# A change to a kernel

A Trainium2 kernel in raw Bass for eight cores. Each change is traced through the code before it is run; then its result is given, and at the end why.

## The inputs

The reference program's inputs, by name, type and shape, before any split over the cores:

~~~text
x: float32 [2, 256, 512]
ctx_4096: float32 [2, 512, 512]
L0_xattn_x1_scale: float32 [1]
L0_xattn_x1_zp: float32 [1]
L0_xattn_x2_scale: float32 [1]
L0_xattn_x2_zp: float32 [1]
L0_ffn_gate_w: float32 [1376, 512]
L0_ffn_up_w: float32 [1376, 512]
L0_ffn_down_w: float32 [512, 1376]
L0_ffn_gate_scale: float32 []
L0_ffn_up_scale: float32 []
L0_ffn_down_scale: float32 []
L1_xattn_Wq: float32 [512, 4096]
L1_xattn_Wk: float32 [512, 512]
L1_xattn_Wv: float32 [512, 512]
L1_xattn_Wo: float32 [4096, 512]
L1_ffn_gate_w: float32 [512, 8]
L1_ffn_expert_w: float32 [8, 512, 512]
L2_xattn_Wq: float32 [512, 4096]
L2_xattn_Wk: float32 [512, 1024]
L2_xattn_Wv: float32 [512, 1024]
L2_xattn_Wo: float32 [4096, 512]
L2_xattn_q_norm_w: float32 [128]
L2_xattn_k_norm_w: float32 [128]
L2_ffn_w1: int32 [5504, 64]
L2_ffn_s1: float32 [11008]
L2_ffn_w2: int32 [5504, 64]
L2_ffn_s2: float32 [11008]
L2_ffn_w3: int32 [5504, 64]
L2_ffn_s3: float32 [11008]
L3_xattn_Wq: float32 [512, 512]
L3_xattn_bq: float32 [512]
L3_xattn_Wk: float32 [512, 512]
L3_xattn_bk: float32 [512]
L3_ffn_router_weight: float32 [64, 512]
L3_ffn_router_bias: float32 [64]
L3_ffn_expert_bias: float32 [64, 512]
~~~

## The kernel

This version passes the check below. Parts that the changes do not touch are left out, as marked.

~~~python
from collections import Counter
from contextlib import ExitStack
import concourse.bass as bass
from concourse import mybir
F32 = mybir.dt.float32
F32R = mybir.dt.float32r
BF16 = mybir.dt.bfloat16
I32 = mybir.dt.int32
ALU = mybir.AluOpType
ACT = mybir.ActivationFunctionType
AX = mybir.AxisListType
CORES = 8
P = 128
B, SQ, D = 2, 256, 512
SC = 512
QUARTERS = CORES // B
OWN = SQ // QUARTERS
KT = D // P
TT = SQ // P
CT = SC // P
KV = SC + SQ
KVT = KV // P
HD = 128
HEADS = 32
KV_HEADS = {2: 4, 4: 8}
GROUPS = 8
PAIR = 2
INTER = 1376
IT = -(-INTER // P)
EXPERTS = 8
ROUTED = 64
GROUP = 64
HALF = GROUP // 2
HT = 12
ROUND = 1.5 * 2.0 ** 23
MID = 128.0
BIG = 3.0e38
MSB = (4, None, ALU.arith_shift_right)
LSB = (28, 28, ALU.logical_shift_left, ALU.arith_shift_right)
def tiles_of(block):
    return TT if block <= 4 else 1
def nibble_of(kind, column):
    return int((kind * HALF + column * INTER) % (2 * GROUP) >= GROUP)
def classes(kind, nibble):
    r = [x for x in range(4) if nibble_of(kind, x) == nibble]
    return slice(r[0], r[1] + 1, r[1] - r[0])
CHUNKS = [("w1", 0), ("w3", 0), ("w1", 1), ("w3", 1), ("w1", 2), ("w3", 2), *[("w2", k) for k in range(4)]]
BUFFERS = 3
SLOT = 2048
POOL_SHARE = {"w_gu": 0.75, "w_dn": 0, "w_o4": 1, "w_xk": 1}
def parts_of(n):
    return 3 if CHUNKS[n][0] == "w2" else 2
def scaled(n):
    return [("DM", n, i) for i in range(parts_of(n))]
def chunk_width(n):
    return 3 * D if CHUNKS[n][0] == "w2" else SLOT
def slot_of(load):
    return load[0]
def array_of(load):
    return load[1]
def width_of(load):
    return {"w_dn": D, "w_gu": SLOT // 2}.get(array_of(load), SLOT)
def piece(step):
    _, load, i, n = step
    size = width_of(load) // n
    share = POOL_SHARE.get(array_of(load), 0.625)
    return i * size, i * size + int(size * share), i * size + size
def lo_parts(step):
    lo, mid, hi = piece(step)
    return int(mid > lo) + int(mid < hi)
def split(load, n=1):
    return [(k, load, i, n) for i in range(n) for k in ("HI", "LO")]
def loaded(slot, array, row):
    load = (slot, array, row)
    return [("W", load), *split(load)]
def adds(step):
# ... lines 77 to 109 left out
    if k == "X":
        return {"exp": 1}
    if k == "R":
        return {"rinv": 1, "p_ready": 1}
    if k in ("T", "KT"):
        return {"t_full": 2, "t_done": 2, "hi": 2}
# ... lines 116 to 133 left out
    def __init__(self):
        self.value = Counter(g_done=2, t_done=2)
    def at(self, sem, more=0):
        return self.value[sem] + more
    def any(self, sem, more=0):
        return self.value[sem] + more > 0
    def even(self, sem, more=0):
        return (self.value[sem] + more) % 2
    def passed(self, step):
        self.value.update(adds(step))
def followed(block, jobs):
    out = []
    for tt in range(tiles_of(block)):
        out += [*jobs[tt], ("bn", block, tt)]
    return out + [("xn", block, tt) for tt in range(tiles_of(block))]
def turned(block):
    return [("xnT", tt) for tt in range(tiles_of(block))]
def start_steps():
    return [("start",), *followed(0, [[]] * TT), ("scale",), *[("xqT", tt) for tt in range(TT)], ("quantise",),
            *loaded("A", "w_gu", 0), ("sums",), *followed(1, [[("qmm", tt)] for tt in range(TT)]),
            ("W", ("dn0", "w_dn", 0)), ("W", ("B", "w_gu", 1))]
def ffn_steps():
    def gu(i):
        return [*loaded("AB"[i % 2], "w_gu", i)] if i < IT else []
    def dn(i):
        return [*loaded(f"dn{i % 2}", "w_dn", i)] if i < IT else []
# ... lines 160 to 170 left out
def attention1_steps():
    units = 8 * GROUPS
    per_kv = units // KV_HEADS[2]
    def brought(load, n):
        parts = split(load, n)
        return [[("W", load), *parts[0:2]], *[parts[i:i + 2] for i in range(2, 2 * n, 2)]]
# ... lines 177 to 180 left out
    for u in range(units - 2):
        j, r = divmod(u, 8)
        more = j + 1 < GROUPS
        out += [("S", u + 2), ("T", u), ("X", u + 2)]
        if r == 0 and j:
            out += [("PV", 2 * j - 1)]
        if r == 1 and j:
            out += [("Wo", 2)]
        if r == 2 and j:
            out += [("Wo", 3)]
        if r == 3 and more:
            out += [("q", j + 1, 0)]
        if u % per_kv in (per_kv - 6, per_kv - 4) and per_kv < u < units - per_kv:
            out += [("K", u // per_kv + 1, (u % per_kv - per_kv + 6) // 2)]
        if u == 0:
# ... lines 196 to 200 left out
        if r == 7:
            out += [("Wo", 1)]
        if r == 2 and j:
            pieces = brought(("B", "w_o2", j), 4)
        if r == 6 and j + 2 < GROUPS:
            pieces = brought(("A", "w_q2", j + 2), 4)
        if r == 6 and j + 2 == GROUPS:
            pieces = brought(("A", "w_ex", 0), 4)
        out += [*(pieces.pop(0) if pieces else []), ("R", u + 2)]
    return out + [("W", ("B", "w_ex", 1)), ("W", ("A", "w_ex", 2)), ("T", units - 2), ("Wo", 0), ("T", units - 1), ("Wo", 1), ("PV", 2 * GROUPS - 1),
                  *followed(3, [[("Wo", 2)], [("Wo", 3)]])]
def experts_steps():
    loads = [("AB"[e % 2], "w_ex", e) for e in range(EXPERTS)] + [("A", "w_v4", 0)]
    keys = ("C", "w_k4", 0)
    out = [("begin",), *turned(3), *split(loads[1], 2), *[("E", 0, tt) for tt in range(TT)], *[("gate", tt) for tt in range(TT)]]
    for e in range(EXPERTS - 1):
        out += [("W", loads[n]) for n in (e + 3,) if n < len(loads)]
        out += [("EX", e, tt) for tt in range(TT)] + split(loads[e + 2], 2)
        out += [("E", e + 1, tt) for tt in range(TT)]
        out += [*([("W", keys)] if e == 0 else []), *(split(keys, 4)[2 * e - 2:2 * e] if e else [])]
    return out + followed(4, [[("EX", EXPERTS - 1, tt)] for tt in range(TT)])
# ... lines 222 to 224 left out
    def queries(g):
        return ("B" if g == 0 else "A" if g % 2 else "Q", "w_q4", g)
    def of_queries(g):
        return [("W", queries(g))] if g < n_kv else []
    def of_output(g):
        return split(("B", "w_o4", g), 2)
    def weights(slot, array, g):
        return [("W", (slot, array, g))] if g < n_kv else []
    def of(k, g):
        return [(k, g)] if g < n_kv else []
    def fill(g):
        if g >= half:
            return []
        return [("KN", m, 1) for m in range(2 * g + 2, 2 * g + 4)] if g < 2 else [("V", m, 1) for m in range(3 * g - 6, 3 * g - 3)]
    def scores(g):
        return [[[(k, u)] if g < n_kv else [] for k in "SXR"] for u in (2 * g, 2 * g + 1)]
    second_k = ("C", "w_k4", 1)
    (s0, x0, r0), (s1, x1, r1) = scores(0)
    out = [("begin",), ("KN", 0, 0), ("W", queries(0)), ("KN", 1, 0), *turned(4),
           ("KN", 2, 0), ("KN", 3, 0), *[("V", m, 0) for m in range(CT)], *[("KN", m, 0) for m in range(CT, KVT)],
           ("W", queries(1)), ("W", second_k), ("QT", 0), ("W", ("B", "w_o4", 0)), ("KT", 0), ("V", CT, 0), *split(second_k, 2), ("W", ("C", "w_v4", 1)),
           ("V", CT + 1, 0), ("W", queries(2)),
           ("QN", 0), *s0, *s1, *x0, *r0, *x1, *r1,
           ("KN", 0, 1), ("KT", 1), ("KN", 1, 1), ("QT", 1), ("W", queries(3))]
    second = split(("C", "w_v4", 1), 2)
    plain = n_kv - 2
    for g in range(n_kv):
        (s0, x0, r0), (s1, x1, r1) = scores(g + 1)
        b = of_output(g) if g < plain else []
        keys = split(("C", "w_xk", 0), 2)
        brought = {half - 1: [("PK", 0), ("SC", 0), ("PK", 1), ("SC", 1)], half + 1: [("PK", 2), ("SC", 2), ("W", ("E", "w_o4", n_kv - 1)), ("PK", 3)],
                   half + 2: [("SC", 3), ("PK", 4)]}.get(g, [])
        if g == n_kv - 1:
            out += [("T", 2 * g), ("DM", 2, 0), ("Wp", g - 1), ("T", 2 * g + 1), ("DM", 2, 1), ("SC", 4), ("PK", 5), ("ck", 1),
                    ("PP", g), ("DS", 3), ("PK", 6), ("DM", 3, 0), ("ck", 2), ("DM", 3, 1), ("SC", 5), ("fold4",)]
            continue
        out += [("T", 2 * g), *of("QN", g + 1), *s0, ("T", 2 * g + 1), *s1, *x0, *x1, *(scaled(g - half - 1) if g > half else []), *r0, *r1,
                *([("Wo", g - 1)] if g else []), *of("KT", g + 2), *(second[2:] if g == 2 else []), *b, *([("W", ("B", "w_o4", g + 1))] if g < plain else []),
                *([("DS", g - half)] if g >= half else []),
                *of("QT", g + 2), *of_queries(g + 4), *(keys[2 * (g - half):2 * (g - half) + 2] if g >= half else []),
                *([("ck", 0)] if g == half + 2 else []),
                *([("W", ("C", "w_xk", 0))] if g == 2 else []), ("PV" if g < plain else "PP", g), *brought, *fill(g), *(second[0:2] if g == 1 else [])]
    return out + followed(5, [[]]) + [("ck", 3)]
def ffn2_steps():
    queries, rows = ("R", "w_xq", 0), ("Q", "ctx_rows", 0)
    def dequantised(n):
        return [("DS", n), *scaled(n)]
    out = [("begin",), ("xT", 5), *dequantised(4), ("SC", 6), ("PK", 7), *dequantised(5), ("SC", 7), ("PK", 8), ("GT", 0),
           *dequantised(6), ("SC", 8), ("PK", 9), *dequantised(7), ("SC", 9), ("GT", 1), ("W", queries), ("W", rows),
           *dequantised(8), *dequantised(9), ("GT", 2), *[("D2", kind) for kind in range(4)]]
    return out + followed(6, [[("fold",)]])
def cross_steps():
    return [("begin",), ("xT", 6), ("cq",), ("cs",), ("ct",), *followed(7, [[("cpv",)]])]
def router_steps():
    return [("begin",), ("xT", 7), ("rl",), ("choose",), ("rx",), ("rt",), ("rm",)]
def blocks_of_steps(blocks):
    return [start_steps(), ffn_steps(), attention1_steps(), experts_steps(), attention2_steps(), ffn2_steps(),
            cross_steps(), router_steps()][:blocks]
def build_program(nc, ins, out, blocks=8):
    ctx = ExitStack()
    with ctx:
        sems = {}
        def sem(name):
            if name not in sems:
                sems[name] = ctx.enter_context(nc.semaphore(name))
            return sems[name]
        def sb(scope, name, shape, dt=F32):
            return scope.enter_context(nc.sbuf_tensor(name, shape, dt))
        def pair(scope, name, shape):
            return (sb(scope, name + "_hi", shape, F32R), sb(scope, name + "_lo", shape, F32R))
        X = sb(ctx, "X", [P, TT, D])
        H = pair(ctx, "H", [P, KT, KV])
        raw = {s: sb(ctx, "raw_" + s, [P, SLOT]) for s in "AB"}
        w = {"B": pair(ctx, "w_B", [P, SLOT])}
        ident = sb(ctx, "ident", [P, P])
        both = sb(ctx, "both", [P, P])
        ones = sb(ctx, "ones", [P, 2])
        ones_bf = sb(ctx, "ones_bf", [P, P], BF16)
        neg_half = sb(ctx, "neg_half", [P, 8])
        small = sb(ctx, "small", [P, 7])
        moments = sb(ctx, "moments", [P, TT, 6])
        mean_var = sb(ctx, "mean_var", [P, TT, 2])
        var = sb(ctx, "var", [P, TT])
        rstd = sb(ctx, "rstd", [P, TT])
        qk_w = sb(ctx, "qk_w", [P, 3])
        eps = sb(ctx, "eps", [P, 1])
        bias_c = sb(ctx, "bias_c", [P, 2, KT])
        gate_raw = sb(ctx, "gate_raw", [P, KT, EXPERTS])
        gate_w = pair(ctx, "gate_w", [P, KT, EXPERTS])
        top = sb(ctx, "top", [P, 4])
        nbias = sb(ctx, "nbias", [P, 4])
        rsum = sb(ctx, "rsum", [P, 4])
        rinv = sb(ctx, "rinv", [P, 4])
        with ExitStack() as scope:
            for s in "AC":
                w[s] = pair(scope, "w_" + s, [P, SLOT])
        with ExitStack() as scope:
            raw["Q"] = sb(scope, "raw_Q", [P, SLOT])
            raw["R"] = sb(scope, "raw_R", [P, SLOT])
        with ExitStack() as scope:
            sb(scope, "under_ffn1", [P, 4 * SLOT])
            raw["C"] = sb(scope, "raw_C", [P, SLOT])
            xn = sb(scope, "xn", [P, TT, D])
            ctx_raw = sb(scope, "ctx_raw", [P, CT, D])
            ctxT_raw = sb(scope, "ctxT_raw", [P, KT, SC])
            ctx_q = sb(scope, "ctx_q", [P, CT, D], BF16)
            xq_T = sb(scope, "xq_T", [P, KT, TT * P], BF16)
            derived = sb(scope, "derived", [P, 8])
            cz = sb(scope, "cz", [P, D])
            row_bias = sb(scope, "row_bias", [P, TT])
            q_tmp = sb(scope, "q_tmp", [P, D])
            inner = [pair(scope, f"inner{i}", [P, TT * P]) for i in range(2)]
            gated = sb(scope, "gated", [P, TT * P])
            silu = sb(scope, "silu", [P, TT * P])
            for i in range(2):
                raw[f"dn{i}"] = sb(scope, f"raw_dn{i}", [P, D])
                w[f"dn{i}"] = pair(scope, f"w_dn{i}", [P, D])
        with ExitStack() as scope:
            sb(scope, "under_attention1", [P, 4 * SLOT])
            OX = pair(scope, "OX", [P, 2, PAIR * SQ])
            PT = [pair(scope, f"PT{i}", [P, KVT, PAIR * SQ]) for i in range(2)]
            VX = pair(scope, "VX", [P, KVT, D])
            KX = [pair(scope, f"KX{i}", [P, KV]) for i in range(2)]
            QX = pair(scope, "QX", [P, 2, PAIR * SQ])
            prob = [sb(scope, f"prob{i}", [P, KV]) for i in range(2)]
        with ExitStack() as scope:
            sb(scope, "under_experts", [P, 5 * SLOT + TT * D])
            WIDE = EXPERTS + 6
            padded = sb(scope, "padded", [P, TT, WIDE])
            top8 = sb(scope, "top8", [P, TT, 8])
            left = sb(scope, "left", [P, TT, WIDE])
            chosen = sb(scope, "chosen", [P, TT, EXPERTS])
            ntop = sb(scope, "ntop", [P, TT])
            e_exp = sb(scope, "e_exp", [P, TT, EXPERTS])
            e_sum = sb(scope, "e_sum", [P, TT])
            e_inv = sb(scope, "e_inv", [P, TT])
            e_w = sb(scope, "e_w", [P, TT, EXPERTS])
        OWN4 = 4 * OWN
        with ExitStack() as scope:
            sb(scope, "under_attention2", [P, 5 * SLOT])
            XO = sb(scope, "XO", [P, KT, OWN])
            sb(scope, "beside_XO", [P, KT, OWN])
            PT4 = pair(scope, "PT4", [P, KVT, OWN4])
            VX4_0 = pair(scope, "VX4_0", [P, KVT, D])
            k_nat = [sb(scope, f"k_nat{i}", [P, KVT, 4, HD]) for i in range(2)]
            VX4 = [VX4_0, pair(scope, "VX4_1", [P, KVT, D])]
            KX4 = pair(scope, "KX4", [P, KV])
            OX4 = sb(scope, "OX4", [P, 4, 2 * OWN], F32R)
            QX4 = pair(scope, "QX4", [P, OWN4])
            prob4 = [sb(scope, f"prob4{i}", [P, KV]) for i in range(2)]
            k_ss = [sb(scope, f"k_ss{i}", [P, 4]) for i in range(2)]
            k_r = [sb(scope, f"k_r{i}", [P, 4]) for i in range(2)]
            OXP = sb(scope, "OXP", [P, 4, 2 * OWN])
            q_sq = sb(scope, "q_sq", [P, OWN4])
            qvar = sb(scope, "qvar", [P, 2])
            rq = [sb(scope, f"rq{i}", [P, 2]) for i in range(2)]
        with ExitStack() as scope:
# ... lines 382 to 386 left out
            KC = sb(scope, "KC", [P, KT, SC])
# ... lines 388 to 395 left out
            XP = sb(scope, "XP", [P, KT, OWN])
            silu2 = [sb(scope, f"silu2{i}", [P, 4, OWN]) for i in range(2)]
            XC = sb(scope, "XC", [P, KT, OWN])
            QC = sb(scope, "QC", [P, KT, P])
            stat_c = sb(scope, "stat_c", [P, 4])
            prob_c = sb(scope, "prob_c", [P, SC])
            PC = sb(scope, "PC", [P, CT * P])
            XR = sb(scope, "XR", [P, KT * P])
# ... lines 404 to 416 left out
        banks = ctx.enter_context(nc.psum_tensor("banks", [P, 8, 512], F32))
        flat = banks[:, :, :].rearrange("p b n -> p (b n)")
        S = [flat[:, 1024 * i:1024 * i + KV] for i in range(2)]
        Y = [banks[:, i, :] for i in range(4)]
        T = [banks[:, 4 + i, :] for i in range(2)]
        G = [banks[:, 6 + i, :] for i in range(2)]
        GU2 = [[Y[2], Y[3]], [Y[0], Y[1]]]
        SPAN = {0: (0, SC), 1: (SC, KV)}
        def latents(h, kt, tt):
            return h[:, kt, SC + tt * P:SC + tt * P + P]
        def latents_all(h, tt):
            return h[:, :, SC + tt * P:SC + tt * P + P]
        def f32(ap):
            return ap.bitcast(F32)
        def hi_half(stacked):
            return stacked[:, :, 0:OWN]
        def lo_half(stacked):
            return stacked[:, :, OWN:2 * OWN]
        def both_halves(ap):
            return ap.rearrange("p k (s n) -> p k s n", s=2)
        def two_copies(ap):
            return ap.unsqueeze(1).to_broadcast([P, 2, OWN])
        def twice(ap):
            return ap.unsqueeze(2).to_broadcast([P, ap.shape[1], 2, OWN])
        small_names = {n: i for i, n in enumerate(("s1", "z1", "s2", "z2", "gate", "up", "down"))}
        def sc(name):
            i = small_names[name]
            return small[:, i:i + 1]
        def probs(block, u):
            return (prob if block == 2 else prob4)[u % 2]
        def turned_probs(block, u, part, half):
            if block == 2:
                return PT[u // 4 % 2][part][:, 3 * half:3 * half + 3, (u % 4) * P:(u % 4) * P + P]
            return PT4[part][:, 3 * half:3 * half + 3, (u % 2) * P:(u % 2) * P + P]
        def values(block, m, chunk, part):
            return (VX if block <= 2 else VX4[chunk])[part][:, m, :]
        def pairs_of(bank):
            return bank.rearrange("p (t w n) -> p t w n", w=2, n=OWN)
        def walk(c, do):
            for block, steps in enumerate(blocks_of_steps(blocks)):
                for s in steps:
                    do(s, block)
                    c.passed(s)
        block = ctx.enter_context(nc.Block())
        @block.sync
        def _(sp):
            c = Counts()
            def do(step, block):
                k = step[0]
                if k == "start":
                    sp.dma_start(small[:, :], ins["small"]).then_inc(sem("dma_small"), 16)
                    sp.dma_start(X[:, :, :], ins["x"].rearrange("(t p) d -> p t d", p=P)).then_inc(sem("dma_x"), 16)
                    sp.dma_start(ctx_raw[:, :, :], ins["ctx"].rearrange("(t p) d -> p t d", p=P)).then_inc(sem("dma_ctx"), 16)
                elif k == "context":
                    sp.dma_start(ctxT_raw[:, :, :], ins["ctxT"]).then_inc(sem("dma_ctxT"), 16)
                    sp.dma_start(gate_raw[:, :, :], ins["gate_w"]).then_inc(sem("dma_gate"), 16)
                    sp.dma_start(qk_w[:, 0:2], ins["qk_norm"]).then_inc(sem("dma_qk"), 16)
                elif k == "W":
                    slot, dram, i = step[1]
                    if block == 5:
                        sp.wait_ge(sem("i_full"), c.at("i_full"))
                    if slot == "C" and block == 3:
                        sp.wait_ge(sem("g_full"), c.at("g_full"))
                    if block == 4 and slot != "C":
                        sp.wait_ge(sem("g_full"), c.at("g_full"))
                    if slot == "E":
# ... lines 483 to 487 left out
                elif k in ("PK", "SC"):
# ... lines 489 to 500 left out
                    else:
                        m = 3 * D if which == "w2" else SLOT
                        sp.dma_start(scales[n % 2][:, 0:m], ins["scale_" + which][ch]).then_inc(sem(f"dma_scale{n % 2}"), 16)
                elif k == "begin" and block == 4:
                    sp.dma_start(bias_c[:, :, :], ins["b_cross"]).then_inc(sem("dma_bc"), 16)
                elif k == "begin" and block == 5:
                    sp.wait_ge(sem("xn"), c.at("xn"))
                    sp.dma_start(r_raw[:, :, :], ins["router_w"]).then_inc(sem("dma_r"), 16)
# ... lines 509 to 515 left out
        def _(pe):
            c = Counts()
            def mm3(o, a, b, start, stop):
                nc.tensor.matmul(o, a[0], b[0], start=start, stop=False)
                nc.tensor.matmul(o, a[0], b[1], start=False, stop=False)
                return nc.tensor.matmul(o, a[1], b[0], start=False, stop=stop)
            def stacked2(o, a, b, start, stop):
                nc.tensor.matmul(o, a, b[0], start=start, stop=False)
                return nc.tensor.matmul(o, a, b[1], start=False, stop=stop)
            def folded(o, a):
                return nc.tensor.matmul(o, a, both[:, 0:OWN], start=True, stop=True)
            keys_done, queries_done = {}, {}
            keys_turned, turned_at, heads_out, summed, dequantised, landed = {}, {}, {}, {}, {}, {}
            def over(pair_, f):
                return tuple(f(t) for t in pair_)
            def bank_g():
                pe.wait_ge(sem("g_done"), c.at("g_done", -1))
                return G[c.even("g_full")]
            def bank_t(more=0):
                pe.wait_ge(sem("t_done"), c.at("t_done", more - 1))
                return T[c.even("t_full", more)]
            def weights(slot):
                pe.wait_ge(sem("lo_" + slot), c.at("lo_" + slot))
                return w[slot]
            def do(step, block):
                k = step[0]
                if k in ("xnT", "xqT", "xT"):
                    tt = 0 if k == "xT" else step[1]
                    if block == 0 and tt == 0:
                        pe.wait_ge(sem("const"), 1)
                    pe.wait_ge(sem("xn"), c.at("xn", tt + 1 - tiles_of(block)))
# ... lines 547 to 590 left out
                elif k in ("V", "KN"):
                    _, m_, chunk = step
                    w_ = weights("C" if k == "KN" or chunk else "B" if block <= 2 else "A")
                    if m_ == 0:
                        pe.wait_ge(sem("ctx_lo"), KT)
                    if m_ == CT and k == "V" and chunk == 0:
                        pe.wait_ge(sem("t_done"), c.at("t_done"))
                    g = bank_g()
# ... lines 599 to 604 left out
                elif k == "K":
                    _, g_, n = step
                    w_ = weights("C")
                    lo, hi = SPAN[n]
                    if n == 1 and g_ == 0:
                        pe.wait_ge(sem("t_done"), c.at("t_done"))
                    g = bank_g()
# ... lines 612 to 658 left out
                elif k == "S":
# ... lines 660 to 672 left out
                    if u >= 2:
                        pe.wait_ge(sem("exp"), c.at("exp", -1 if block == 2 else 0))
                    s = S[u % 2]
                    for lo, hi in SPAN.values():
# ... lines 677 to 690 left out
                elif k in ("PV", "PP"):
# ... lines 692 to 702 left out
                    m.then_inc(sem("g_full"), 1)
                elif k == "Wo" and block == 2:
                    half, tt = divmod(step[1], 2)
                    w_ = weights("B")
# ... lines 707 to 714 left out
                elif k == "Wo":
# ... lines 716 to 718 left out
                    for h in range(4):
                        for part in range(2):
                            m = nc.tensor.matmul(g, OX4[:, h, :], w_[part][:, h * D:h * D + D], start=h + part == 0,
                                                 stop=h == 3 and part == 1)
                    m.then_inc(sem("g_full"), 1)
                elif k == "Wp":
# ... lines 725 to 777 left out
                elif k == "D2":
# ... lines 779 to 781 left out
                    for m_ in range(3):
                        m = nc.tensor.matmul(Y[0], inT[:, 3 * kind + m_, :], dq[6 + kind][:, m_ * D:m_ * D + D],
                                             start=kind + m_ == 0, stop=kind == 3 and m_ == 2)
                    m.then_inc(sem("d_full"), 1)
                elif k == "ck":
# ... lines 787 to 799 left out
                            m = nc.tensor.matmul(g[:, dt * P:dt * P + P], raw["R"][:, kt * D + dt * P:kt * D + dt * P + P],
                                                 two_copies(XC[:, kt, :]), start=kt == 0, stop=kt == KT - 1)
# ... lines 802 to 836 left out
            def units_ahead(block, u, units):
                if block == 2:
                    return min(1, units - 1 - u)
                return 1 - u % 2
            walk(c, do)
        @block.scalar
        def _(act):
            c = Counts()
            copy = nc.scalar.activation
            def do(step, block):
# ... lines 847 to 890 left out
                elif k == "xnT":
                    tt = step[1]
                    act.wait_ge(sem("t_full"), c.at("t_full", 1))
                    src = T[c.even("t_full")].rearrange("p (k n) -> p k n", k=KT)
                    if block == 4 and tt == 0:
                        copy(XO[:, :, :], src[:, :, 0:OWN], ACT.Copy)
                    copy(latents_all(H[0], tt), src, ACT.Copy).then_inc(sem("hi"), 1)
# ... lines 898 to 947 left out
                elif k == "X":
# ... lines 949 to 951 left out
                    copy(probs(block, u)[:, :], S[u % 2], ACT.Exp, bias=nbias[:, u % 4:u % 4 + 1], scale=scale,
                         accum_out=rsum[:, u % 4:u % 4 + 1]).then_inc(sem("exp"), 1)
                elif k == "T":
                    u = step[1]
# ... lines 956 to 959 left out
                elif k == "PV":
# ... lines 961 to 964 left out
                    else:
                        copy(hi_half(OX4), g[:, 0:OWN4].rearrange("p (h n) -> p h n", n=OWN), ACT.Copy).then_inc(sem("hi"), 1)
                elif k == "gate" and step[1] == TT - 1:
                    act.wait_ge(sem("e_bias"), 1)
                    for tt in range(TT):
# ... lines 970 to 984 left out
            walk(c, do)
        @block.vector
        def _(dve):
            c = Counts()
            chained = [0]
            brought = {}
            def chain(instruction):
                chained[0] += 1
                instruction.then_inc(sem("dve"), 1)
                dve.wait_ge(sem("dve"), chained[0])
            ts, tt_, stt = nc.vector.tensor_scalar, nc.vector.tensor_tensor, nc.vector.scalar_tensor_tensor
            def split_lo(dst, src, hi_, done, more=1):
                dve.wait_ge(sem("hi"), c.at("hi", more))
                tt_(dst, src, f32(hi_), ALU.subtract).then_inc(sem(done), 1)
            def rounded(dst, src, last):
                chain(ts(src, src, 0.0, 255.0, ALU.max, ALU.min))
                last(ts(dst, src, ROUND, ROUND + MID, ALU.add, ALU.subtract))
            def do(step, block):
                k = step[0]
                if k == "start":
# ... lines 1005 to 1007 left out
                    d = derived
                    nc.vector.reciprocal(d[:, 0:1], sc("s1"))
                    nc.vector.reciprocal(d[:, 1:2], sc("s2"))
                    ts(d[:, 2:3], sc("z1"), -1.0, MID, ALU.mult, ALU.add)
                    ts(d[:, 3:4], sc("z2"), -1.0, MID, ALU.mult, ALU.add)
# ... lines 1013 to 1015 left out
                elif k == "bn":
# ... lines 1017 to 1025 left out
                    x = G[c.even("g_full", -1)] if n == 5 else X[:, tt, :]
                    chain(nc.vector.bn_stats(moments[:, tt, :], x))
                    chain(nc.vector.bn_aggr(mean_var[:, tt, :], moments[:, tt, :]))
                    ts(var[:, tt:tt + 1], mean_var[:, tt, 1:2], 1e-5, None, ALU.add).then_inc(sem("var"), 1)
                    if n == 5:
                        nc.vector.tensor_copy(X[:, 0, :], x).then_inc(sem("g_done"), 1)
                elif k == "xn":
                    _, n, tt = step
# ... lines 1034 to 1052 left out
                elif k == "begin":
# ... lines 1054 to 1056 left out
                    if block == 3:
                        chain(nc.vector.memset(padded[:, :, 0:6], BIG))
                elif k == "xnT":
                    tt = step[1]
# ... lines 1061 to 1066 left out
                    dve.wait_ge(sem("rowsum"), 1)
                    chain(ts(row_bias[:, :], Y[2][:, 0:2 * TT:2], derived[:, 3:4], derived[:, 5:6], ALU.mult, ALU.add))
                elif k == "qmm":
                    tt = step[1]
                    dve.wait_ge(sem("g_full"), c.at("g_full", 1))
                    stt(q_tmp[:, :], G[c.even("g_full")], row_bias[:, tt:tt + 1], cz[:, :], ALU.add, ALU.add)\
                        .then_inc(sem("g_done"), 1)
                    dve.wait_ge(sem("g_done"), c.at("g_done", 1))
                    chain(stt(X[:, tt, :], q_tmp[:, :], derived[:, 4:5], X[:, tt, :], ALU.mult, ALU.add))
                elif k == "GU":
                    if c.any("inner"):
                        dve.wait_ge(sem("inner"), c.at("inner"))
                    dve.wait_ge(sem("silu"), c.at("silu", 1))
                    stt(gated[:, :], G[c.even("g_full")][:, SQ:2 * SQ], sc("up"), silu[:, :], ALU.mult, ALU.mult)\
                        .then_inc(sem("g_done"), 1)
                elif k == "GT":
                    i = step[1]
                    dve.wait_ge(sem("silu"), c.at("silu", 1))
                    tt_(both_halves(inT[:, 4 * i:4 * i + 4, :]), twice(silu2[i % 2][:, :, :]), pairs_of(GU2[i % 2][1]), ALU.mult)\
                        .then_inc(sem("i_done"), 1)
                elif k == "Yadd":
                    tt = step[1]
                    dve.wait_ge(sem("y_full"), c.at("y_full", tt + 1 - TT))
                    chain(stt(X[:, tt, :], Y[tt], sc("down"), X[:, tt, :], ALU.mult, ALU.add))
                elif k == "K":
                    _, g_, n = step
                    lo, hi = SPAN[n]
                    split_lo(KX[g_ % 2][1][:, lo:hi], G[c.even("g_full")][:, 0:hi - lo], KX[g_ % 2][0][:, lo:hi], "g_done")
                elif k == "KN":
                    _, m_, chunk = step
                    dve.wait_ge(sem("k_r"), c.at("k_r", 1))
                    tt_(k_nat[chunk][:, m_, :, :], G[c.even("g_full")].rearrange("p (h d) -> p h d", d=HD),
                        k_r[m_ % 2][:, :].unsqueeze(2).to_broadcast([P, 4, HD]), ALU.mult).then_inc(sem("g_done"), 1)
                elif k == "KT":
                    for half in range(2):
                        hi_, lo_ = (t[:, 3 * P * half:3 * P * half + 3 * P] for t in KX4)
                        dve.wait_ge(sem("hi"), c.at("hi", half + 1))
                        stt(lo_, T[c.even("t_full", half)][:, 0:3 * P], qk_w[:, 2:3], f32(hi_), ALU.mult, ALU.subtract)\
                            .then_inc(sem("t_done"), 1)
                elif k == "LO":
                    slot, (_, at, end) = slot_of(step[1]), piece(step)
                    if at < end:
                        dve.wait_ge(sem("hi_" + slot), c.at("hi_" + slot))
                        tt_(w[slot][1][:, at:end], raw[slot][:, at:end], f32(w[slot][0][:, at:end]), ALU.subtract)\
                            .then_inc(sem("lo_" + slot), 1)
                elif k == "q":
                    half = step[2]
                    dve.wait_ge(sem("hi"), c.at("hi", 1))
                    stt(QX[1][:, half, :], G[c.even("g_full")], HD ** -0.5, f32(QX[0][:, half, :]), ALU.mult, ALU.subtract)\
                        .then_inc(sem("g_done"), 1)
                elif k == "QT":
                    dve.wait_ge(sem("q_sq"), c.at("q_sq", 1))
                    stt(QX4[1][:, :], G[c.even("g_full")][:, 0:OWN4], HD ** -0.5, f32(QX4[0][:, :]), ALU.mult, ALU.subtract)\
                        .then_inc(sem("g_done"), 1)
                elif k == "QN":
                    dve.wait_ge(sem("g_full"), c.at("g_full", 1))
                    ts(qvar[:, :], G[c.even("g_full")][:, 0:2], 1.0 / HD, 1e-6, ALU.mult, ALU.add).then_inc(sem("g_done"), 1)
                elif k == "V":
                    _, m_, chunk = step
                    split_lo(values(block, m_, chunk, 1), G[c.even("g_full")], values(block, m_, chunk, 0), "g_done")
                elif k == "S":
                    u = step[1]
                    dve.wait_ge(sem("s_full"), c.at("s_full", 1))
                    nc.vector.reduce_max(top[:, u % 4:u % 4 + 1], S[u % 2], AX.X).then_inc(sem("s_max"), 1)
                    dve.wait_ge(sem("s_max"), c.at("s_max", 1))
                    if block == 4 and u % 2 == 0:
                        dve.wait_ge(sem("rq"), c.at("rq"))
                    scale = rq[u // 2 % 2][:, u % 2:u % 2 + 1] if block == 4 else 1.0
                    ts(nbias[:, u % 4:u % 4 + 1], top[:, u % 4:u % 4 + 1], scale, -1.0, ALU.mult, ALU.mult)\
                        .then_inc(sem("bias"), 1)
                elif k == "R":
                    u = step[1]
                    dve.wait_ge(sem("exp"), c.at("exp"))
                    nc.vector.reciprocal(rinv[:, u % 4:u % 4 + 1], rsum[:, u % 4:u % 4 + 1]).then_inc(sem("rinv"), 1)
                elif k == "T":
                    u = step[1]
                    for half in range(2):
                        src = T[c.even("t_full", half)][:, 0:3 * P].rearrange("p (k n) -> p k n", k=3)
                        hi_, lo_ = (turned_probs(block, u, part, half) for part in range(2))
                        split_lo(lo_, src, hi_, "t_done", more=half + 1)
                elif k == "PV":
                    g = G[c.even("g_full")]
                    if block == 2:
                        hi_, lo_ = (t[:, step[1] % 2, :] for t in OX)
                        split_lo(lo_, g, hi_, "g_done")
                    else:
                        split_lo(lo_half(OX4), g[:, 0:OWN4].rearrange("p (h n) -> p h n", n=OWN), hi_half(OX4), "g_done")
                elif k == "Wo" and block == 2:
                    tt = step[1] % 2
                    dve.wait_ge(sem("g_full"), c.at("g_full", 1))
                    dve.wait_ge(sem("g_done"), c.at("g_done"))
                    tt_(X[:, tt, :], G[c.even("g_full")], X[:, tt, :], ALU.add).then_inc(sem("g_done"), 1)
                elif k == "Wo":
                    dve.wait_ge(sem("g_full"), c.at("g_full", 1))
                    if step[1] == 0:
                        g = G[c.even("g_full")]
                        tt_(acc4[0:OWN], g[0:OWN], X[0:OWN, 0, :], ALU.add)
                        nc.vector.tensor_copy(acc4[OWN:2 * OWN], g[OWN:2 * OWN]).then_inc(sem("g_done"), 1)
                    else:
                        dve.wait_ge(sem("g_done"), c.at("g_done"))
                        tt_(acc4, G[c.even("g_full")], acc4, ALU.add).then_inc(sem("g_done"), 1)
                elif k == "PP":
                    dve.wait_ge(sem("g_full"), c.at("g_full", 1))
                    g = G[c.even("g_full")][:, 0:OWN4].rearrange("p (h n) -> p h n", n=OWN)
                    nc.vector.tensor_copy(both_halves(OXP[:, :, :]), twice(g)).then_inc(sem("g_done"), 1)
                elif k == "Wp":
                    dve.wait_ge(sem("g_full"), c.at("g_full", 1))
                    dve.wait_ge(sem("g_done"), c.at("g_done"))
                    tt_(acc4[0:OWN], G[c.even("g_full")][0:OWN], acc4[0:OWN], ALU.add).then_inc(sem("g_done"), 1)
                elif k == "fold":
                    dve.wait_ge(sem("d_full"), c.at("d_full"))
                    x = X[:, 0, :].rearrange("p (d r) -> p r d", r=4)
                    chain(tt_(x, Y[0].rearrange("p (r d) -> p r d", r=4), x, ALU.add))
                elif k == "gate":
                    tt = step[1]
                    dve.wait_ge(sem("g_full"), c.at("g_full", 1))
                    nc.vector.tensor_copy(padded[:, tt, 6:WIDE], G[c.even("g_full")][:, 0:EXPERTS]).then_inc(sem("g_done"), 1)
                    if tt == TT - 1:
                        dve.wait_ge(sem("g_done"), c.at("g_done", 1))
                        for t in range(TT):
                            i_ = nc.vector.max(top8[:, t, :], padded[:, t, :])
                        chain(i_)
                        ts(ntop[:, :], top8[:, :, 6], -1.0, None, ALU.mult).then_inc(sem("e_bias"), 1)
                        for t in range(TT):
                            i_ = nc.vector.match_replace(left[:, t, :], top8[:, t, :], padded[:, t, :], -BIG)
                        chain(i_)
                        dve.wait_ge(sem("e_exp"), TT)
                        chain(ts(chosen[:, :, :], left[:, :, 6:WIDE], -BIG, None, ALU.is_le))
                        chain(tt_(e_exp[:, :, :], e_exp[:, :, :], chosen[:, :, :], ALU.mult))
                        chain(nc.vector.reduce_sum(e_sum[:, :], e_exp[:, :, :], AX.X))
                        chain(nc.vector.reciprocal(e_inv[:, :], e_sum[:, :]))
                        for t in range(TT):
                            i_ = ts(e_w[:, t, :], e_exp[:, t, :], e_inv[:, t:t + 1], None, ALU.mult)
                        chain(i_)
                elif k == "EX":
                    _, e, tt = step
                    dve.wait_ge(sem("e_full"), TT * e + tt + 1)
                    if e:
                        dve.wait_ge(sem("e_done"), TT * (e - 1) + tt + 1)
                    else:
                        dve.wait_ge(sem("g_done"), c.at("g_done"))
                    stt(X[:, tt, :], Y[(TT * e + tt) % 4], e_w[:, tt, e:e + 1], X[:, tt, :], ALU.mult, ALU.add).then_inc(sem("e_done"), 1)
                elif k == "DS":
                    n = step[1]
# ... lines 1211 to 1226 left out
                elif k == "DM":
                    _, n, part = step
                    size = chunk_width(n) // parts_of(n)
                    at = slice(part * size, part * size + size)
                    dve.wait_ge(sem("nib"), c.at("nib"))
                    dve.wait_ge(sem(f"dma_scale{n % 2}"), brought["SC", n])
                    tt_(dq[n][:, at], dq[n][:, at].bitcast(I32), scales[n % 2][:, at], ALU.mult).then_inc(sem("dq"), 1)
                elif k in ("PK", "SC"):
                    dma = f"dma_pk{step[1] % BUFFERS}" if k == "PK" else f"dma_scale{step[1] % 2}"
                    brought[step] = c.at(dma, 16)
                elif k == "ck":
                    dt = step[1]
                    dve.wait_ge(sem("dma_bc"), 16)
                    dve.wait_ge(sem("g_full"), c.at("g_full", 1))
                    ts(KC[:, dt, :], G[c.even("g_full")], bias_c[:, 1, dt:dt + 1], None, ALU.add).then_inc(sem("g_done"), 1)
                elif k == "cq":
                    dve.wait_ge(sem("dma_bc"), 16)
                    dve.wait_ge(sem("g_full"), c.at("g_full", 1))
                    bias = bias_c[:, 0, :].unsqueeze(2).to_broadcast([P, KT, P])
                    tt_(QC[:, :, :], G[c.even("g_full")].rearrange("p (k n) -> p k n", n=P), bias, ALU.add).then_inc(sem("g_done"), 1)
                elif k == "cs":
                    dve.wait_ge(sem("c_full"), 1)
                    chain(nc.vector.reduce_max(stat_c[:, 0:1], Y[1], AX.X))
                    ts(stat_c[:, 1:2], stat_c[:, 0:1], -D ** -0.5, None, ALU.mult).then_inc(sem("c_bias"), 1)
                elif k == "cpv":
                    dve.wait_ge(sem("c_exp"), 1)
                    chain(nc.vector.reciprocal(stat_c[:, 3:4], stat_c[:, 2:3]))
                    dve.wait_ge(sem("g_full"), c.at("g_full", 1))
                    stt(X[:, 0, :], G[c.even("g_full")], stat_c[:, 3:4], X[:, 0, :], ALU.mult, ALU.add).then_inc(sem("g_done"), 1)
                elif k == "rl":
                    dve.wait_ge(sem("dma_rb"), 16)
                    dve.wait_ge(sem("g_full"), c.at("g_full", 1))
                    tt_(r_log[:, :], G[c.even("g_full")][:, 0:ROUTED], r_bias[:, :], ALU.add).then_inc(sem("g_done"), 1)
                elif k == "choose":
                    dve.wait_ge(sem("g_done"), c.at("g_done"))
                    chain(nc.vector.reduce_max(r_stat[:, 0:1], r_log[:, :], AX.X))
                    ts(r_stat[:, 1:2], r_stat[:, 0:1], -1.0, None, ALU.mult).then_inc(sem("r_bias"), 1)
                    dve.wait_ge(sem("r_exp"), 1)
                    chain(nc.vector.reciprocal(r_stat[:, 3:4], r_stat[:, 2:3]))
                    chain(ts(r_sc[:, :], r_exp[:, :], r_stat[:, 3:4], None, ALU.mult))
                    chain(nc.vector.max(r_top[:, :], r_sc[:, :]))
                    chain(nc.vector.match_replace(r_left[:, :], r_top[:, :], r_sc[:, :], -1.0))
                    stt(r_dense[:, :], r_left[:, :], 0.0, r_sc[:, :], ALU.is_lt, ALU.mult).then_inc(sem("r_dense"), 1)
                    chain(nc.vector.reduce_sum(r_stat[:, 4:5], r_top[:, :], AX.X))
                elif k == "rx":
                    chain(stt(X[:, 0, :], xn[:, 0, :], r_stat[:, 4:5], X[:, 0, :], ALU.mult, ALU.add))
                elif k == "rm":
                    dve.wait_ge(sem("g_full"), c.at("g_full", 1))
                    tt_(X[:, 0, :], G[c.even("g_full")], X[:, 0, :], ALU.add).then_inc(sem("g_done"), 1)
            walk(c, do)
            dve.wait_ge(sem("g_done"), c.at("g_done"))
        @block.gpsimd
        def _(pool):
            c = Counts()
            def hi_part(dst, src):
                return nc.gpsimd.tensor_scalar(dst, src, 1.0, 1.0, ALU.mult, ALU.mult)
            def lo_part(dst, src, hi_):
                return nc.gpsimd.tensor_tensor(dst, src, f32(hi_), ALU.subtract)
            def split(parts, src, own, done):
                hi_part(parts[0], src).then_inc(sem(own), 1)
                split_count[0] += 1
                pool.wait_ge(sem(own), split_count[0])
                lo_part(parts[1], src, parts[0]).then_inc(sem(done), 1)
            split_count = [0]
            def do(step, block):
                k = step[0]
                if k == "start":
                    nc.gpsimd.memset(neg_half[:, :], -0.5)
                    nc.gpsimd.memset(ones_bf[:, :], 1.0)
                    nc.gpsimd.memset(ones[:, :], 1.0)
                    nc.gpsimd.memset(eps[:, :], 1e-6)
                    nc.gpsimd.memset(ident[:, :], 0.0).then_inc(sem("blank"), 1)
                    pool.wait_ge(sem("blank"), 1)
                    nc.gpsimd.affine_select(out=ident[:, :], in_=ident[:, :], compare_op=ALU.not_equal, fill=1.0, base=0,
                                            pattern=[[-1, P]], channel_multiplier=1).then_inc(sem("const"), 1)
                    pool.wait_ge(sem("const"), 1)
                    for half in (slice(0, OWN), slice(OWN, 2 * OWN)):
                        i_ = nc.gpsimd.tensor_tensor(both[:, half], ident[:, 0:OWN], ident[:, OWN:2 * OWN], ALU.add)
                    i_.then_inc(sem("folds"), 1)
                elif k == "bn":
                    tt = step[2]
                    pool.wait_ge(sem("var"), c.at("var", 1))
                    nc.gpsimd.tensor_tensor(rstd[:, tt:tt + 1], var[:, tt:tt + 1], neg_half[:, 0:1], ALU.pow)\
                        .then_inc(sem("rstd"), 1)
                elif k == "lows":
                    kt = step[1]
                    pool.wait_ge(sem("ctx_hi"), kt + 1)
                    lo_part(H[1][:, kt, 0:SC], ctxT_raw[:, kt, :], H[0][:, kt, 0:SC]).then_inc(sem("ctx_lo"), 1)
                elif k == "gate_split":
                    pool.wait_ge(sem("dma_gate"), 16)
                    split((gate_w[0][:, :, :], gate_w[1][:, :, :]), gate_raw[:, :, :], "pool", "gate_split")
                elif k == "LO":
                    slot, (at, end, _) = slot_of(step[1]), piece(step)
                    if at < end:
                        pool.wait_ge(sem("hi_" + slot), c.at("hi_" + slot))
                        lo_part(w[slot][1][:, at:end], raw[slot][:, at:end], w[slot][0][:, at:end]).then_inc(sem("lo_" + slot), 1)
                elif k == "GU":
                    i = step[1]
                    pool.wait_ge(sem("hi"), c.at("hi", 1))
                    lo_part(inner[i % 2][1][:, :], gated[:, :], inner[i % 2][0][:, :]).then_inc(sem("inner"), 1)
                elif k == "R":
                    u = step[1]
                    pool.wait_ge(sem("rinv"), c.at("rinv", 1))
                    p = probs(block, u)
                    nc.gpsimd.tensor_scalar(p[:, :], p[:, :], rinv[:, u % 4:u % 4 + 1], 1.0, ALU.mult, ALU.mult)\
                        .then_inc(sem("p_ready"), 1)
            walk(c, do)
def kernel(**inputs):
    import numpy as np
    from concourse import bacc as _bacc
    from concourse import mybir as _mybir
    from concourse.bass_utils import run_bass_kernel_spmd as _run
    v = {k: np.asarray(a) for k, a in inputs.items()}
    def tiled(w):
        return w.reshape(-1, P, w.shape[-1]).transpose(1, 0, 2).reshape(P, -1)
    def columns(w, n):
        return np.stack([tiled(w[:, at:at + n]) for at in range(0, w.shape[1], n)])
    def padded_rows(w, n):
        return np.concatenate([w, np.zeros((n - w.shape[0], *w.shape[1:]), w.dtype)])
    gate_t, up_t = (padded_rows(v[f"L0_ffn_{x}_w"], IT * P).T for x in ("gate", "up"))
    both = np.stack([gate_t.reshape(KT, P, IT, P), up_t.reshape(KT, P, IT, P)])
    down_t = padded_rows(v["L0_ffn_down_w"].T, IT * P)
    hidden = np.array([(kind + 4 * (4 * m + i)) * HALF + s for kind in range(4) for m in range(3) for i in range(4)
                       for s in range(HALF)])
    real = np.minimum(hidden, INTER)
    def packed_up(i):
        p = padded_rows(v[f"L2_ffn_w{i}"].reshape(INTER, 2, 2, GROUP), INTER + 1)[real]
        return p.transpose(2, 3, 1, 0).reshape(P, 2, 3, D).transpose(2, 0, 1, 3).reshape(3, P, -1)
    def scales_up(i):
        s = padded_rows(v[f"L2_ffn_s{i}"].reshape(INTER, 2, 2, 2), INTER + 1)[real]
        s = np.repeat(s.transpose(2, 1, 3, 0).reshape(2, KT, -1), GROUP, axis=0)
        return s.reshape(P, KT, 3, D).transpose(2, 0, 1, 3).reshape(3, P, -1)
    d = np.arange(D).reshape(-1, 4).T.reshape(-1)
    flat = d[None, :] * INTER + real[:, None]
    inside = (hidden < INTER)[:, None]
    def kinds(a, at, end):
        a = np.concatenate([a.reshape(-1), np.zeros(1, a.dtype)])[np.where(inside, at, end)]
        return a.reshape(4, 3, P, D).transpose(0, 2, 1, 3).reshape(4, P, -1)
    small = [v[f"L0_xattn_{x}"] for x in ("x1_scale", "x1_zp", "x2_scale", "x2_zp")]
    small += [v[f"L0_ffn_{x}_scale"] for x in ("gate", "up", "down")]
    shared = {
        "small": np.broadcast_to(np.stack([a.reshape(()) for a in small]), (P, 7)),
        "w_gu": both.transpose(3, 2, 1, 0, 4).reshape(IT, P, -1),
        "w_dn": down_t.reshape(IT, P, D),
        "qk_norm": np.stack([v["L2_xattn_q_norm_w"], v["L2_xattn_k_norm_w"]], axis=1),
        "gate_w": tiled(v["L1_ffn_gate_w"]).reshape(P, KT, EXPERTS),
        "w_ex": np.stack([tiled(e) for e in v["L1_ffn_expert_w"]]),
        "packed_w1": packed_up(1), "packed_w3": packed_up(3),
        "scale_w1": scales_up(1), "scale_w3": scales_up(3),
        "packed_w2": kinds(v["L2_ffn_w2"], flat // (2 * GROUP) * GROUP + flat % GROUP, v["L2_ffn_w2"].size),
        "scale_w2": kinds(v["L2_ffn_s2"], flat // GROUP, v["L2_ffn_s2"].size),
        "w_xq": tiled(v["L3_xattn_Wq"].T)[None], "w_xk": tiled(v["L3_xattn_Wk"].T)[None],
        "b_cross": np.stack([v[f"L3_xattn_b{x}"].reshape(KT, P).T for x in "qk"], axis=1),
        "router_w": tiled(v["L3_ffn_router_weight"].T).reshape(P, KT, ROUTED),
        "router_b": np.broadcast_to(v["L3_ffn_router_bias"], (P, ROUTED)),
        "expert_b": v["L3_ffn_expert_bias"],
    }
    for n, layer in ((2, 1), (4, 2)):
        for x in "qkv":
            shared[f"w_{x}{n}"] = columns(v[f"L{layer}_xattn_W{x}"], 4 * HD)
        shared[f"w_o{n}"] = np.stack([tiled(o) for o in v[f"L{layer}_xattn_Wo"].reshape(GROUPS, 4 * HD, D)])
    shared = {k: np.ascontiguousarray(a) for k, a in shared.items()}
    in_maps = []
    by_batch = []
    for b in range(B):
        c4 = v["ctx_4096"][b]
        by_batch.append({"ctx": np.ascontiguousarray(c4), "ctx_rows": np.ascontiguousarray(tiled(c4)[None]),
                         "ctxT": np.ascontiguousarray(c4.T.reshape(KT, P, SC).transpose(1, 0, 2))})
    for core in range(CORES):
        b, quarter = divmod(core, QUARTERS)
        x = np.ascontiguousarray(np.roll(v["x"][b], -quarter * OWN, axis=0))
        in_maps.append({"in_" + k: a for k, a in {**shared, **by_batch[b], "x": x}.items()})
    nc = _bacc.Bacc("TRN2", target_bir_lowering=False, num_devices=1)
    ins = {k[3:]: nc.dram_tensor(k, a.shape, _mybir.dt.from_np(a.dtype), kind="ExternalInput").ap() for k, a in in_maps[0].items()}
    out = nc.dram_tensor("out", (OWN, D), F32, kind="ExternalOutput").ap()
# ... lines 1402 to 1405 left out
~~~

## The check

Each version is built for the chip and then run in the instruction-level simulator with its race detector on. The run must end, and the outputs must be finite and agree with the reference within bounds. A version can fail by a data race, a semaphore race, a deadlock, NaN or inf, wrong values, a read of memory that it has not written, or a refusal by the build. The simulator fills memory that was never written with NaN and refuses most reads of bytes that still belong to an earlier tile.

## Change 1, to the kernel above

~~~diff
--- before.py
+++ after.py
@@ -308,6 +308,7 @@
         rstd = sb(ctx, "rstd", [P, TT])
         qk_w = sb(ctx, "qk_w", [P, 3])
         eps = sb(ctx, "eps", [P, 1])
+        neg_one = sb(ctx, "neg_one", [P, 1])
         bias_c = sb(ctx, "bias_c", [P, 2, KT])
         gate_raw = sb(ctx, "gate_raw", [P, KT, EXPERTS])
         gate_w = pair(ctx, "gate_w", [P, KT, EXPERTS])
@@ -1134,10 +1135,6 @@
                     scale = rq[u // 2 % 2][:, u % 2:u % 2 + 1] if block == 4 else 1.0
                     ts(nbias[:, u % 4:u % 4 + 1], top[:, u % 4:u % 4 + 1], scale, -1.0, ALU.mult, ALU.mult)\
                         .then_inc(sem("bias"), 1)
-                elif k == "R":
-                    u = step[1]
-                    dve.wait_ge(sem("exp"), c.at("exp"))
-                    nc.vector.reciprocal(rinv[:, u % 4:u % 4 + 1], rsum[:, u % 4:u % 4 + 1]).then_inc(sem("rinv"), 1)
                 elif k == "T":
                     u = step[1]
                     for half in range(2):
@@ -1294,6 +1291,7 @@
                     nc.gpsimd.memset(neg_half[:, :], -0.5)
                     nc.gpsimd.memset(ones_bf[:, :], 1.0)
                     nc.gpsimd.memset(ones[:, :], 1.0)
+                    nc.gpsimd.memset(neg_one[:, :], -1.0)
                     nc.gpsimd.memset(eps[:, :], 1e-6)
                     nc.gpsimd.memset(ident[:, :], 0.0).then_inc(sem("blank"), 1)
                     pool.wait_ge(sem("blank"), 1)
@@ -1326,6 +1324,8 @@
                     lo_part(inner[i % 2][1][:, :], gated[:, :], inner[i % 2][0][:, :]).then_inc(sem("inner"), 1)
                 elif k == "R":
                     u = step[1]
+                    pool.wait_ge(sem("exp"), c.at("exp"))
+                    nc.gpsimd.tensor_tensor(rinv[:, u % 4:u % 4 + 1], rsum[:, u % 4:u % 4 + 1], neg_one[:, :], ALU.pow).then_inc(sem("rinv"), 1)
                     pool.wait_ge(sem("rinv"), c.at("rinv", 1))
                     p = probs(block, u)
                     nc.gpsimd.tensor_scalar(p[:, :], p[:, :], rinv[:, u % 4:u % 4 + 1], 1.0, ALU.mult, ALU.mult)\
~~~

### Trace

1. Hunks, in order.
 - A new SBUF tensor `neg_one` [P, 1] F32 after `eps`, in the outer `ctx`.
 - The DVE branch `R` goes: `wait_ge(exp)`, then the reciprocal of `rsum[u%4]` into `rinv[u%4]`, which increments `rinv`.
 - Pool `start` gains `memset(neg_one, -1.0)`.
 - Pool `R` gains `wait_ge(exp, c.at("exp"))` and a `pow` of `rsum[u%4]` with `neg_one` into `rinv[u%4]`, which increments `rinv`.

2. Space. Outer tensors: 61440 (X, H, raw A/B, w_B) + 1024 (ident, both) + 900 of small ones = 63364 bytes. The attention2 scope: 40960 + 2048 (XO pair) + 12288 + 24576 + 24576 + 24576 + 6144 + 2048 + 2048 + 6144 + 64 + 2048 + 1024 + 24 = 148568. The sum is 211932 against about 212992 (the SBUF page's 208 KiB). Rounding small tensors up to 32 bytes adds about 356, leaving roughly 700. `neg_one` needs 4 to 32 bytes. Attention1 totals 63364 + 141312 = 204676. The last scope's list is partly left out, so its total cannot be formed.

3. Operands. `tensor_tensor` on Pool with `ALU.pow` over SBUF F32 [P, 1] operands has the form of the `rstd` instruction. All three new operands are SBUF. `rsum` sums exponentials shifted by the row maximum, so it is positive, and power -1 gives its finite reciprocal.

4. Is `neg_one` written before its first read? The memset precedes `memset(ident)...then_inc(blank)` and `wait_ge(blank, 1)`. The GPSIMD page warns that consecutive Pool instructions do not order different cores. Here each core reads only the partitions it wrote, and it runs its shares in order. The later `const` wait and the first `exp` wait also lie between. The name is outside all scopes, so no overlay reuses it.

5. Counts on `exp`. Attention1, u=0: `X` 2 is passed before `R` 2, so `c.at("exp")` is 3 and exponentials 0 to 2 are complete. A middle trip, u=30, gives R 32 and count 33; the last, u=61, gives R 63 and count 64. In attention2 both `x0, x1` precede `r0, r1`, so the count covers both (initially `x0, r0` asks only for the first). The old DVE wait used the same value.

6. Counts on `rinv`. `adds` gives `R` one `rinv` and one `p_ready`. Only Pool now increments `rinv`, once per R, and it waits `c.at("rinv", 1)` immediately. For the first R that is 1. The scalar read of `rinv` therefore follows the completed `pow`, across any cores.

7. Can ACT overwrite `rsum[u%4]` while Pool reads it? The next writer is X(u+4). Pool's `pow` ends before its scale raises `p_ready`; the PE turns the scaled probabilities and raises `t_full`, after which ACT's T(u) copies to `hi`. ACT is FIFO and has T(u) before X(u+2) in attention1, and T(2g), T(2g+1) before X(2g+2) in attention2. The PE's wait lines on `p_ready` are left out and untouched; given that the PE consumes scaled data, X(u+4) is ordered. `rinv[u%4]` is read and rewritten by Pool alone, and the exp wait of R(u+4) lies behind the same chain.

8. What did the removed DVE `exp` wait also protect? DVE's S(v) overwrites `nbias[v%4]`, read by X(v-4). PE's S waits `c.at("exp", -1)` in block 2: at S(v), v exponentials are counted, so v-1 are required and X(v-2) is complete. `s_full` passes this to DVE. Block 4 uses offset 0. `top[v%4]` is covered too, since X(v-2) needed an earlier bias and DVE is in order.

9. Some other DVE writes near R: `LO` waits `hi_slot`; `K`, `V`, `T`, `PV`, `q` wait `hi`; `QT` waits `q_sq`; `KN` waits `k_r`; `Wo`, `PP`, `QN` wait `g_full`. Could `qvar` be rewritten too early? DVE's next even `S` waits `rq`, raised after `qvar` is consumed, and it precedes the next QN. DVE never touches `prob`.

10. Deadlock? Pool formerly waited for `rinv`, which itself waited for the same `exp` value. The dependency on ACT is unchanged and DVE has one blocker fewer, so no new cycle forms.

11. Forecast: a pass. The riskiest new access is Pool's read of `rsum[u%4]`, closed in front by `pool.wait_ge(sem("exp"), c.at("exp"))` and behind by the `rinv` wait feeding `p_ready`. Residual doubt lies in the hidden ACT and PE waits and the unseen last scope.

Verdict before the run: it passes the check (chance of passing: 90 in 100).

### Result

The version passed the check. It also gave the right result on a Trainium2 chip.

## Why change 1 passed

A near version read memory that it had not written, or went out of bounds:

~~~text
RuntimeError: Attempt to read data for sbuf tensor prob40 (id: 106) accessed memory that's potentially conflicting with
  - prob1 (line 292, 
~~~

From that version to this one:

~~~diff
--- before.py
+++ after.py
@@ -1325,5 +1325,5 @@
                 elif k == "R":
                     u = step[1]
-                    pool.wait_ge(sem("exp"), c.at("exp") - (1 if block == 4 and u % 2 == 0 else 0))
+                    pool.wait_ge(sem("exp"), c.at("exp"))
                     nc.gpsimd.tensor_tensor(rinv[:, u % 4:u % 4 + 1], rsum[:, u % 4:u % 4 + 1], neg_one[:, :], ALU.pow).then_inc(sem("rinv"), 1)
                     pool.wait_ge(sem("rinv"), c.at("rinv", 1))
~~~

The most fragile place is the first `R` of attention2. Its order is `*s0, *s1, *x0, *r0, *x1, *r1`, so when `r0` runs only one exponential of this block is counted. `pool.wait_ge(sem("exp"), c.at("exp"))` asks for exactly that one. With 64 from attention1, the count is 65.

The near version subtracted 1 for even `u` in block 4 and waited only for 64, a count that attention1 had already given. Pool could then compute `rinv` from attention1's old `rsum` and scale `prob40` before ACT's `X` had written it. By the printed shapes most of its bytes (2048 of 3072 per partition) were still those of `prob1`, which the message names as the conflict. The reader is likely the Pool `tensor_scalar` on `p`; the message names the tensor, not the instruction.

In later pairs `*x0, *x1` precede `*r0`, so the count less 1 still covers the even unit. Only the first pair breaks.

The deciding rule comes from the code: the wait must include the `X` whose `probs` and `rsum` are read. Behind the `pow`, `pool.wait_ge(sem("rinv"), c.at("rinv", 1))` orders the scalar's read, as the GPSIMD page asks when cores may differ. `neg_one` is written before the `blank` wait.

The trace in hindsight. The forecast was right. Step 5 decided it: it ran the counts 3, 33 and 64 and noted that "initially `x0, r0` asks only for the first", the very place where the near version broke. Steps 4 and 6 closed `neg_one` and the `rinv` handoff. The space sums recount to 211932 and 204676, and the rounding to 356. Step 7 rested on PE's left-out `p_ready` waits, step 9 partly on the left-out raiser of `rq`, and step 2 could not total the last scope. The passing build settles the space, and the check found no race through the hidden waits. The chip run gave the right result too.

To carry over. When a consumer's counted wait moves to another engine, recompute the count at the first unit of each block, where the step order may differ from the steady loop, and confirm that it includes the producer of every buffer read after it that no other wait covers.
